# A change to a kernel

A Trainium2 kernel in raw Bass. Each change is traced through the code before it is run; then its result is given, and at the end why.

## The inputs

From the reference program:

~~~python
kernel_name = 'mk_adaln_d1_jaxref_r8_506a92'
~~~

The reference program's inputs, by name, type and shape:

~~~text
L0_attn_x: float32 [4, 512, 128]
L0_attn_wq: float32 [128, 1024]
L0_attn_wk: float32 [128, 256]
L0_attn_wv: float32 [128, 256]
L0_attn_wr: float32 [128, 64]
L0_attn_wo: float32 [1024, 128]
L0_ffn_w_router: float32 [128, 8]
L0_ffn_w_up: float32 [7, 128, 512]
L0_ffn_w_gate: float32 [7, 128, 512]
L0_ffn_w_down: float32 [7, 512, 128]
L0_ffn_ws_up: float32 [128, 512]
L0_ffn_ws_gate: float32 [128, 512]
L0_ffn_ws_down: float32 [512, 128]
L0_c: float32 [4, 128]
L0_wmod: float32 [128, 768]
~~~

## The kernel

This version passes the check below. Parts that the changes do not touch are left out, as marked.

~~~python
from contextlib import ExitStack
import concourse.bass as bass
from concourse import mybir
import numpy as np
F32 = mybir.dt.float32
F16 = mybir.dt.float16
U32 = mybir.dt.uint32
ALU = mybir.AluOpType
ACT = mybir.ActivationFunctionType
AX_X = mybir.AxisListType.X
P = 128
B, T, DIM = 4, 512, 128
H, KV, HD, NODES = 16, 4, 64, 4
TB = T // P
NT = B * TB
NH = B * H
STEPS = NH * TB
HALF = HD // 2
SPAN = 8
PAIRS = H // 2
GROUP = H // KV
E, HID = 8, 512
SORTED = (B * T + (E - 1) * (P - 1)) // P
ROW = DIM + 2
TOKENS = B * T
UNITS, PIECES, PIECE = E, 6, 256
BIG = 32768.0
# ... lines 28 to 31 left out
EPS = 1e-5
def block_kernel(nc, x, wq, wk, wv, wr, wo, w_router, w_up, w_gate, w_down, ws_up, ws_gate, ws_down,
                 c, wmod, inv_freq, out):
    ctx = ExitStack()
    with ctx:
        def sb(name, shape, dt=F32):
            return ctx.enter_context(nc.sbuf_tensor(name, shape, dt))
        def sem(name):
            return ctx.enter_context(nc.semaphore(name))
        ctx.enter_context(nc.allow_non_contiguous_dma(reason="small transposed loads"))
        psum = ctx.enter_context(nc.psum_tensor("psum", [P, 8, 512], F32))
        bank = [psum[:, i, :] for i in range(8)]
        bank16 = [b_.bitcast(F16) for b_ in bank]
        psM = bank[7]
        ident = sb("ident", [P, P])
# ... lines 47 to 49 left out
        before = sb("before", [P, P], F16)
        ones16 = sb("ones16", [P, P], F16)
        ones = sb("ones", [P, P])
# ... lines 53 to 62 left out
        w_rt = sb("w_rt", [P, E])
# ... lines 64 to 66 left out
        mod = sb("mod", [P, 6, B])
# ... lines 68 to 70 left out
        garow = sb("garow", [P, B, DIM])
        x1 = sb("x1", [P, NT, DIM])
        stats = sb("stats", [P, NT, 6])
        mv = sb("mv", [P, NT, 2])
        ve = sb("ve", [P, NT])
# ... lines 76 to 82 stand in the diff
        code = sb("code", [P, NS, 2])
        cgap = sb("cgap", [P, NS])
        codes4 = code[:, :, :].rearrange("p (t h) s -> p t h s", h=H)
        gaps3 = cgap[:, :].rearrange("p (t h) -> p t h", h=H)
        arena = sb("arena", [P, 14336])
# ... lines 88 to 111 left out
        accs = sb("accs", [P, 4, T])
        acc = [accs[:, g, :] for g in range(4)]
        accT = accT_flat.rearrange("p (u j t) -> p u j t", u=3, j=TB)
        v_b = sb("v_b", [P, 3, TB, HD])
        yT = sb("yT", [P, PAIRS, T])
        yT_flat = yT[:, :, :].rearrange("p c t -> p (c t)")
        w_mod = probs[:, :, :].rearrange("p g t -> p (g t)")[:, 0:6 * DIM]
        xn = pcs_flat.rearrange("p (t d) -> p t d", d=DIM)
# ... lines 120 to 122 left out
        es = acc[0][:, :].rearrange("p (a s) -> p a s", s=2)
        lmax = acc[1][:, :].rearrange("p (k a) -> p k a", k=2)
# ... lines 125 to 129 left out
        prod = yT_flat[:, 0:NS * 2 * NODES].rearrange("p (a s n) -> p a s n", s=2, n=NODES)
        wst = sb("wst", [P, PIECE])
        whl = sb("whl", [P, 2, PIECE], F16)
        halves_d = nc.dram_tensor("weight_halves", [UNITS, P, 2, 3, HID], F16, kind="Internal").ap()
        xs_d = nc.dram_tensor("sorted_rows", [SORTED * P + TOKENS, ROW], F32, kind="Internal").ap()
        yt_d = nc.dram_tensor("expert_rows", [TOKENS + SORTED * P, DIM], F32, kind="Internal").ap()
        w_sh = R[0][:, :, :, :, :].rearrange("p t e j d -> p (t e j d)").bitcast(F16).rearrange(
# ... lines 137 to 143 stand in the diff
        probs_flat = probs[:, :, :].rearrange("p g t -> p (g t)")
        hidden = [probs_flat[:, 512 * i:512 * (i + 1)] for i in range(2)]
        gateb = [probs_flat[:, 1024 + 512 * i:1536 + 512 * i] for i in range(2)]
        hid16 = [probs_flat[:, 2048 + 512 * i:2560 + 512 * i].bitcast(F16).rearrange("p (l n) -> p l n", l=2)
# ... lines 148 to 152 left out
        counts, below, first, place = [red_flat[:, i:i + n] for i, n in ((0, E), (8, E), (16, E), (24, NT))]
# ... lines 154 to 157 left out
        rl = sb("rl", [P, NT, E])
        rr = sb("rr", [P, 4, NT, E])
        rm = sb("rm", [P, 4, NT])
        one16 = rr[:, 3, :, :].rearrange("p t e -> p (t e)").bitcast(F16)[:, 0:(NT + 1) * E].rearrange(
            "p (t e) -> p t e", e=E)
# ... lines 163 to 173 stand in the diff
            sg0 sg1 sg2 sg3 sg4 sg5 xt_mm xt_hi xt_lo hf_mm gu_mm silu_done hid_done hid_hi hid_lo down_mm sh_mul sh_add
            y_row y_out0 y_out1 y_out2 y_out3 back0 back1 back2 back3 b_mul fin_done""".split()
        S = {n: sem(n) for n in names}
# ... lines 177 to 200 left out
        def turn_bank(what):
            return bank[4 + turn_of[what] % 3]
        def wait_turn(eng, what):
# ... lines 204 to 209 stand in the diff
            if k < 2:
                src = (ws_up, ws_gate)[k] if m == 0 else (w_up, w_gate)[k][m - 1]
                src = src[:, half * PIECE:(half + 1) * PIECE]
            else:
                src = (ws_down if m == 0 else w_down[m - 1])[half * PIECE:(half + 1) * PIECE, :].rearrange(
# ... lines 215 to 217 left out
        def _(sp):
# ... lines 219 to 236 left out
            def load_piece(i):
                src = piece(i // PIECES, i % PIECES)[0]
                dst = wst[:, :] if i % PIECES < 4 else wst[:, :].rearrange("p (c n) -> p c n", c=2)
# ... lines 240 to 254 left out
                    load_piece(i)
            sp.wait_ge(S["w_out"], 16 * UNITS * PIECES)
# ... lines 257 to 265 stand in the diff
                t0, t1 = 4 * g, min(4 * g + 4, SORTED)
                sp.dma_start(xrows[:, t0:t1, :], xs_d[t0 * P:t1 * P, :].rearrange("(t p) c -> p t c", p=P)
                             ).then_inc(S[f"sg{g}"], 16)
            for r in range(4):
                sp.wait_ge(S[f"y_out{r}"], 16 * ((SORTED - r + 3) // 4))
# ... lines 271 to 279 left out
        def _(pool):
# ... lines 281 to 318 left out
            def rotate(n, part):
                u, tiles, h = n % 2, slice(n // H * TB, n // H * TB + TB), n % H
# ... lines 321 to 395 left out
        def _(act):
            act.wait_ge(S["c_in"], 32)
            act.activation(c_e[:, :], c_t[:, :], ACT.Exp, scale=-1.0).then_inc(S["c_exp"], 1)
# ... lines 399 to 415 stand in the diff
            act.wait_ge(S["l_sub"], 1)
            act.activation(ew[:, :], ew[:, :], ACT.Exp).then_inc(S["l_exp"], 1)
            act.preload_act_table(ACT.Sin)
# ... lines 419 to 423 left out
            for i, (kind, half) in enumerate(((0, 0), (0, 1), (1, 0), (1, 1), (2, 0), (2, 1))):
                act.wait_ge(S["mk_t"], i + 1)
                act.activation(mk[0:HD, half * 2:half * 2 + 2, kind, :],
                               bank16[(0, 1, 2, 3, 6, 0)[i]][0:HD, :].rearrange("p (b t) -> p b t", b=2), ACT.Copy,
                               scale=BIG).then_inc(S["mk_ev"], 1)
            def trigonometry(j):
                sine, cosine = [trig[:, j % 2, i, :, :, :, :].rearrange("p h t s f -> p (h t s f)") for i in range(2)]
                act.wait_ge(S["ang_abs"], 2 * j + 2)
                act.activation(sine, sine, ACT.Sin).then_inc(S["trig_done"], 1)
                act.activation(cosine, cosine, ACT.Sin, scale=-1.0, bias=half_pi[:, 0:1]).then_inc(S["trig_done"], 1)
                act.preload_act_table(ACT.Exp)
            trigonometry(0)
            def keep_qk(i):
                n, tb = i // TB, i % TB
# ... lines 438 to 448 left out
            def exponentials(k):
# ... lines 450 to 454 left out
                for e in range(2):
                    area = score_area(k, e)
                    act.wait_ge(S["negmax_done"], 2 * k + e + 1)
                    act.activation((expB if e else expA)[:, k % (4 if e else 3), 0:w], area, ACT.Exp,
                                   bias=negmax[k % 4][:, e:e + 1], accum_out=den[k % 4][:, e:e + 1]
                                   ).then_inc(S["exp_done"], 1)
            def weigh_a(k):
# ... lines 462 to 465 left out
                act.activation(acc[k % 4][:, 0:w], expA[:, k % 3, 0:w], ACT.Copy, scale=coef[k % 4][:, 0:1]
                               ).then_inc(S["wa_done"], 1)
            def keep_y(p):
                act.wait_ge(S["pv_done"], p + 1)
                if p >= PAIRS:
                    act.wait_ge(S["wo_mm"], p // PAIRS)
                act.activation(yT[:, p % PAIRS, :], psM[:, :], ACT.Copy).then_inc(S["y_ev"], 1)
# ... lines 473 to 512 stand in the diff
                    act.wait_ge(S["hid_done"], i - 1)
                act.activation(gateb[i % 2], bank[i % 2][:, :], ACT.Silu).then_inc(S["silu_done"], 1)
# ... lines 515 to 525 left out
            def expert_row(j):
# ... lines 527 to 529 left out
                act.activation(yrows[j % 4], bank[6 + j % 2][:, 0:P], ACT.Copy,
                               scale=xrows[:, j, DIM:DIM + 1]).then_inc(S["y_row"], 1)
# ... lines 532 to 542 left out
        def _(dve):
            dve.wait_ge(S["c_exp"], 1)
            dve.tensor_scalar(c_e[:, :], c_e[:, :], 1.0, None, ALU.add).then_inc(S["c_sum"], 1)
            dve.wait_ge(S["c_sum"], 1)
# ... lines 547 to 578 stand in the diff
            for j in range(2):
                dve.tensor_scalar(mod[:, 3 * j + 1, :], mod[:, 3 * j + 1, :], 1.0, None, ALU.add
                                  ).then_inc(S["mod_done"], 1)
            g_raw = mod[:, :, :].rearrange("p (j k) b -> p j k b", j=2)[:, :, 2, :]
            dve.tensor_scalar(gsign[:, :, :], g_raw, 0.0, 2.0, ALU.is_ge, ALU.mult).then_inc(S["mod_sign"], 1)
            dve.scalar_tensor_tensor(gmag[:, :, :], g_raw, -1.0, g_raw, ALU.mult, ALU.max).then_inc(S["mod_sign"], 1)
            dve.wait_ge(S["mod_sign"], 2)
            dve.tensor_scalar(gmag[:, :, :], gmag[:, :, :], 0.25, None, ALU.max).then_inc(S["mod_mag"], 1)
# ... lines 587 to 593 stand in the diff
                if b:
                    dve.wait_ge(S["ga_mm"], b)
                dve.tensor_scalar(gcol[:, :], ones[:, :], mod[:, 2, b:b + 1], None, ALU.mult).then_inc(S["gcol_done"], 1)
            dve.wait_ge(S["ga_mm"], B)
            dve.tensor_copy(garow[:, :, :].rearrange("p b d -> p (b d)"), psM[:, :]).then_inc(S["ga_ev"], 1)
            dve.wait_ge(S["lg_ev"], 2)
# ... lines 600 to 604 left out
                dve.tensor_tensor(gt[:, i, :], L[:, :, m], L[:, :, n], ALU.is_ge).then_inc(S["rank_s"], 1)
            dve.tensor_reduce(lmax[:, 0, :], L, AX_X, ALU.max).then_inc(S["l_max"], 1)
# ... lines 607 to 609 left out
                dve.tensor_tensor(sc[:, i, :], gt[:, a, :], gt[:, c_, :], op).then_inc(S["rank_m"], 1)
            dve.wait_ge(S["rank_m"], 4)
            for i, a, op in ((0, 2, ALU.add), (1, 0, ALU.subtract), (2, 3, ALU.subtract), (3, 5, ALU.add)):
                dve.tensor_tensor(sc[:, i, :], sc[:, i, :], gt[:, a, :], op).then_inc(S["rank_m"], 1)
            dve.wait_ge(S["rank_m"], 8)
            for n, (v, op) in enumerate(((1.5, ALU.is_gt), (0.5, ALU.is_gt), (-0.5, ALU.is_gt), (1.5, ALU.is_lt))):
                dve.tensor_scalar(M[:, :, n], sc[:, n, :], v, None, op).then_inc(S["l_mem"], 1)
            dve.wait_ge(S["l_mem"], 4)
            dve.tensor_copy(member16.rearrange("p (a n) -> p a n", n=NODES), M[:, :, :]).then_inc(S["mem16"], 1)
# ... lines 619 to 622 left out
            dve.tensor_tensor(sA[:, :, 1], M[:, :, 1], M[:, :, 0], ALU.is_gt).then_inc(S["sel_a"], 1)
            dve.tensor_tensor(sA[:, :, 2], M[:, :, 2], M[:, :, 3], ALU.mult).then_inc(S["sel_a"], 1)
            dve.tensor_copy(sA[:, :, 0:4:3], M[:, :, 0:4:3]).then_inc(S["sel_a"], 1)
            dve.wait_ge(S["sel_a"], 3)
            dve.tensor_scalar(sA[:, :, 3], sA[:, :, 3], 0.0, None, ALU.mult).then_inc(S["sel_a"], 1)
            dve.wait_ge(S["sel_a"], 4)
            dve.tensor_tensor(sB, M[:, :, :], sA, ALU.subtract).then_inc(S["sel_b"], 1)
# ... lines 630 to 642 stand in the diff
                a0, a1 = i * NS // 2, (i + 1) * NS // 2
                for e in range(2):
                    dve.tensor_tensor(prod[:, a0:a1, e, :], bank[4 + i][:, :].rearrange("p (a n) -> p a n", n=NODES),
                                      sel[:, a0:a1, e, :], ALU.mult).then_inc(S["pr_pos"], 1)
            dve.wait_ge(S["pr_pos"], 4)
            dve.tensor_reduce(slot[:, :, :], prod[:, :, :, :], AX_X, ALU.add).then_inc(S["slots_w"], 1)
            def angle_product(j, q):
                n0 = j * SPAN + q * CH
                t0, h0 = n0 // H * TB, n0 % H
# ... lines 652 to 659 left out
            def angle_turns(j, q, part):
                i = 2 * j + q + 1
                a_ = trig[:, j % 2, 0, q * CH:(q + 1) * CH, :, :, 0:RED].rearrange("p h t s f -> p (h t s) f")
                r_ = red[:, :, :]
# ... lines 664 to 688 left out
                    angle_turns(0, q, part)
            dve.wait_ge(S["l_exp"], 1)
# ... lines 691 to 702 stand in the diff
                dve.wait_ge(S["qk_mm"], n + 1)
                dve.wait_ge(S["trig_done"], 2 * (n // SPAN + 1))
                if n >= 1 and e == 0:
                    dve.wait_ge(S["add_done"], 2 * n)
                src = psM.rearrange("p (t j f) -> p t j f", t=TB, f=HALF)
# ... lines 708 to 725 left out
            def inverse_sums(k):
                dve.wait_ge(S["exp_done"], 2 * k + 2)
                dve.reciprocal(rden[k % 4][:, :], den[k % 4][:, :]).then_inc(S["rden_done"], 1)
            def weigh_b(k):
                w = (k % TB + 1) * P
                dve.wait_ge(S["wa_done"], k + 1)
                dve.scalar_tensor_tensor(acc[k % 4][:, 0:w], expB[:, k % 4, 0:w], coef[k % 4][:, 1:2], acc[k % 4][:, 0:w],
# ... lines 733 to 745 stand in the diff
                    row_max(k)
                if k >= 3:
                    weigh_b(k - 3)
                if 1 <= k <= STEPS:
# ... lines 750 to 754 left out
                i = n % SPAN * 3 + s - 1
                if s >= 1 and n // SPAN + 1 < NH // SPAN and i < len(angle_steps):
                    q, part = angle_steps[i]
                    if part < 0:
# ... lines 759 to 775 stand in the diff
            dve.tensor_tensor(rr[:, 1, :, :], rl[:, :, :], top, ALU.is_ge).then_inc(S["r_step"], 1)
            dve.tensor_tensor(rr[:, 0, :, :], rl[:, :, :], top, ALU.subtract).then_inc(S["r_sub"], 1)
            dve.wait_ge(S["r_step"], 2)
            dve.tensor_tensor(rr[:, 2, :, :], rr[:, 1, :, :], rank8[:, :].unsqueeze(1).to_broadcast([P, NT, E]),
                              ALU.mult).then_inc(S["r_step"], 1)
# ... lines 781 to 805 left out
            def shared_rows(b):
                rows = bank[6 + b % 2][:, :].rearrange("p (t d) -> p t d", t=TB)
# ... lines 808 to 814 left out
            def sorted_low(g):
                w = min(4, SORTED - 4 * g) * P
                cols = slice(4 * g * P, 4 * g * P + w)
# ... lines 818 to 823 stand in the diff
            dve.tensor_scalar(counts, ranks[:, NT, :], 1.0 / P, 0.5 - 0.5 / P, ALU.mult, ALU.add).then_inc(S["place_step"], 1)
            dve.wait_ge(S["place_step"], 1)
            dve.tensor_scalar(counts, counts, MAGIC, None, ALU.add).then_inc(S["place_step"], 1)
            dve.wait_ge(S["place_step"], 2)
            dve.tensor_scalar(counts, counts, MAGIC, None, ALU.subtract).then_inc(S["place_step"], 1)
# ... lines 829 to 862 left out
            for b in range(B):
                rows = back[:, b, :, :]
# ... lines 865 to 871 left out
        def _(pe):
            pe.wait_ge(S["c_silu"], 1)
            pe.wait_ge(S["c_in"], 32)
            for j in range(6):
                mm_ = pe.matmul(psM[:, j * B:(j + 1) * B], w_mod[:, j * DIM:(j + 1) * DIM], c_s[:, :],
# ... lines 877 to 889 stand in the diff
                pe.matmul(psM[:, b * DIM:(b + 1) * DIM], gcol[:, :], ident[:, :], start=True, stop=True
                          ).then_inc(S["ga_mm"], 1)
            pe.wait_ge(S["wr_in"], 32)
            for i in range(2):
                pe.wait_ge(S["h_ready"], 2 * i + 2)
# ... lines 895 to 928 left out
            for i, (kind, half) in enumerate(((0, 0), (0, 1), (1, 0), (1, 1), (2, 0), (2, 1))):
# ... lines 930 to 933 left out
                src = member16 if kind == 0 else sel16[:, kind - 1, :]
                dst = bank16[(0, 1, 2, 3, 6, 0)[i]]
# ... lines 936 to 944 left out
            def flip(i):
                n, tb = i // TB, i % TB
# ... lines 947 to 956 left out
            def scores(k):
                n, s = k // TB, k % TB
                u, r, w = n % 2, n % RING, (s + 1) * P
                rows = slice(s * P, w)
# ... lines 961 to 970 left out
            def prob_rows(k):
# ... lines 972 to 977 left out
                mm_.then_inc(S["pt_done"], 1)
            def values(p):
                pe.wait_ge(S["pt_ev"], 2 * TB * (p + 1))
                pe.wait_ge(S["prod_done"], 4 * min(NH, 2 * p + 6))
                for jb in range(TB):
                    for u in range(2):
# ... lines 984 to 997 stand in the diff
                for tb in range(TB):
                    for p in range(PAIRS):
                        mm_ = pe.matmul(psM[:, tb * P:(tb + 1) * P], yT[:, p, tb * P:(tb + 1) * P], w_o[:, p, :],
                                        start=(p == 0), stop=(p == PAIRS - 1))
                mm_.then_inc(S["wo_mm"], 1)
            flip(0)
            flip(1)
            for k in range(STEPS + 2 * TB):
                n, s = k // TB, k % TB
                if k < STEPS:
                    scores(k)
                if k + 2 < STEPS:
# ... lines 1010 to 1019 stand in the diff
                    project_value(n // GROUP + 1)
                if s == 2 and n % H == 2 and n > H:
                    attention_rows(n // H - 1)
                if s == 3 and n + 3 < NH:
                    pe.wait_ge(S["prod_done"], 4 * (n + 3))
                    if n >= 3:
                        pe.wait_ge(S["y_ev"], (n - 1) // 2)
                    pe.wait_ge(S["v_ev"], min(B * KV, n // GROUP + 2))
# ... lines 1028 to 1054 stand in the diff
                    mm_ = pe.matmul(out_[:, (t_ + 1) * E:(NT + 1) * E].rearrange("p (t e) -> p t e", e=E), ones16[:, :],
                                    one16[:, t_:t_ + 1, :].to_broadcast([P, NT - t_, E]), start=False, stop=t_ == NT - 1)
                mm_.then_inc(S["rank_mm"], 1)
            def three(dst, w, x_, start, stop):
# ... lines 1059 to 1065 left out
            def shared_gate_up(i):
                t_, c_ = i // TB, i % TB
# ... lines 1068 to 1074 stand in the diff
            def shared_down(i):
                t_, c_ = i // TB, i % TB
# ... lines 1077 to 1084 left out
                for tb in range(TB):
                    mm_ = three(bank[6 + t_ % 2][:, tb * P:(tb + 1) * P],
                                [hid16[i % 2][:, l, tb * P:(tb + 1) * P] for l in range(2)],
                                [w_sh[:, l, 2, c_ * P:(c_ + 1) * P] for l in range(2)], False, c_ == TB - 1 and tb == TB - 1)
                mm_.then_inc(S["down_mm"], 1)
# ... lines 1090 to 1096 stand in the diff
                    pe.wait_ge(S["xt_lo"], g - 1)
                for j in range(4 * g, min(4 * g + 4, SORTED)):
                    mm_ = pe.transpose(bank[4 + g % 2][:, j % 4 * P:(j % 4 + 1) * P], xrows[:, j, 0:DIM], ident[:, :])
# ... lines 1100 to 1102 left out
            def expert_gate_up(j, e):
# ... lines 1104 to 1106 left out
                rows = [xsT[:, l, j * P:(j + 1) * P] for l in range(2)]
# ... lines 1108 to 1184 left out
~~~

## The check

Each version is built for the chip and then run in the instruction-level simulator with its race detector on. The run must end, and the outputs must be finite and agree with the reference within bounds. A version can fail by a data race, a semaphore race, a deadlock, NaN or inf, wrong values, a read of memory that it has not written, or a refusal by the build. The simulator fills memory that was never written with NaN and refuses most reads of bytes that still belong to an earlier tile.

## Change 1, to the kernel above

~~~diff
--- before.py
+++ after.py
@@ -76,7 +76,7 @@
         sd = sb("sd", [P, NT])
         rs = sb("rs", [P, 3, NT])
         hT = sb("hT", [P, B * T])
-        h2 = hT[:, :].bitcast(F16).rearrange("p (l t) -> p l t", l=2)
+        h2 = hT[:, :].bitcast(F16).rearrange("p (b l t) -> p b l t", b=B, l=2)
         NS = NT * H
         slot = sb("slot", [P, NS, 2])
         wslot = sb("wslot", [P, NS, 2])
@@ -137,7 +137,7 @@
             "p (l k n) -> p l k n", l=2, k=3)
         w_ex = arena[:, 0:(E - 1) * 1536].bitcast(F16).rearrange("p (e l k n) -> p e l k n", l=2, k=3, n=HID)
         gcol4 = R[1][:, :, :, :, :].rearrange("p t e j d -> p (t e j d)")[:, 0:B * P].rearrange("p (b d) -> p b d", b=B)
-        h2T = accs[:, :, :].rearrange("p g t -> p (g t)")
+        h2T = arena[:, 6144:8192]
         hrows = yT_flat[:, 0:NT * ROW].rearrange("p (t c) -> p t c", c=ROW)
         xrows = QK_flat[:, 0:SORTED * ROW].rearrange("p (t c) -> p t c", c=ROW)
         xsT = mk[:, :, :, :].rearrange("p b k t -> p (b k t)")[:, 0:2 * SORTED * P].rearrange("p (l t) -> p l t", l=2)
@@ -163,11 +163,11 @@
         names = """c_in wr_in loaded x_in0 x_in1 x_in2 x_in3 out_done const_done ident_done
             mm_init mm_in0 mm_in1 mm_in2 c_exp c_sum c_rec c_silu mod_mm mod_raw mod_sign mod_mag mod_done
             gcol_done ga_mm ga_ev wq_scaled bn_s bn_a var_e std_dev rs_step xn_done xn_t h_ready
-            lg_mm lg_ev rank_s rank_m l_max l_sub l_exp l_mem mem16 sel_a sel_b sel_cp code_p code_e gap_done
-            codes_done pos_mm pr_pos slots_w mk_t mk_ev pr_w es_done es_sum l_rec w_done
+            lg_mm lg_ev rank_s rank_m l_max l_sub l_exp l_mem mem16 sel_a sel_b sel_cp code_step
+            codes_done pos_mm pr_pos slots_w mk_t mk_ev pr_w w_step w_done
             ang_mul ang_k ang_n ang_r1 ang_r2 ang_clamp ang_abs trig_done qk_mm prod_done add_done q_done kd_done
             k2_done kt_done k_done t_done t_ev v_mm v_ev scores_done negmax_done exp_done rden_done coef_done
-            wa_done acc_done pt_done pt_ev pv_done y_ev wo_mm att_done x1_done
+            wa_done acc_done pt_done pt_ev pv_done y_part y_ev wo_mm att_done x1_part x1_done
             r_mm r_ev r_step r_sub r_exp r_sum r_rec r_one r_pick rank_mm place_step
             place_done ids_step ids_done c_row h2_copy h2_low
             hr_t hr_ev tok_done sent gc_done gb_mm gb_ev zero_set zero_done w_in w_hi w_lo w_out sh_in ex_in
@@ -204,6 +204,7 @@
             i = turn_of[what] - 3
             if i >= 0:
                 eng.wait_ge(S["t_ev" if turns[i][0] == "t" else "pt_ev"], turns[i][1] + 1)
+        last_bank = turn_bank(("pt", STEPS - 3))
         block = ctx.enter_context(nc.Block())
         def piece(m, q):
             k, half = q // 2, q % 2
@@ -257,9 +258,12 @@
             sp.wait_ge(S["t_done"], TB * (NH - 1))
             sp.dma_start(w_sh[:, :, :, :], halves_d[0]).then_inc(S["sh_in"], 16)
             sp.wait_ge(S["prod_done"], 4 * NH)
-            for e in range(E - 1):
-                if e == 5:
+            for e in (0, 1, 2, 3, 6, 4, 5):
+                if e == 6:
                     sp.wait_ge(S["pv_done"], NH // 2)
+                elif e == 4:
+                    sp.wait_ge(S["hr_t"], B)
+                    sp.wait_ge(S["h2_low"], B)
                 sp.dma_start(w_ex[:, e, :, :, :], halves_d[e + 1]).then_inc(S["ex_in"], 16)
             sp.wait_ge(S["sent"], 16 * NT)
             for g in range((SORTED + 3) // 4):
@@ -399,17 +403,28 @@
             act.preload_act_table(ACT.Sqrt)
             act.wait_ge(S["wr_in"], 32)
             act.activation(w_qk[:, :, 0, :], w_qk[:, :, 0, :], ACT.Copy, scale=HD ** -0.5).then_inc(S["wq_scaled"], 1)
-            def norm(turn, which, dst):
+            def deviations(turn, t0, t1):
                 act.wait_ge(S["var_e"], turn + 1)
-                act.activation(sd[:, :], ve[:, :], ACT.Sqrt).then_inc(S["std_dev"], 1)
-                act.preload_act_table(ACT.Exp)
-                act.wait_ge(S["mod_done"], 3)
-                for b in range(B):
-                    act.wait_ge(S["xn_t"], turn * B + b + 1)
-                    act.activation(dst[:, b * T:(b + 1) * T], bank[b][:, :], ACT.Identity,
-                                   bias=mod[:, which, b:b + 1], scale=mod[:, which + 1, b:b + 1]
-                                   ).then_inc(S["h_ready"], 1)
-            norm(0, 0, hT)
+                act.activation(sd[:, t0:t1], ve[:, t0:t1], ACT.Sqrt).then_inc(S["std_dev"], 1)
+            def modulate(b, which, dst, src):
+                act.activation(dst[:, b * T:(b + 1) * T], src, ACT.Identity, bias=mod[:, which, b:b + 1],
+                               scale=mod[:, which + 1, b:b + 1]).then_inc(S["h_ready"], 1)
+            def second_rows(b):
+                act.wait_ge(S["xn_t"], B + b + 1)
+                modulate(b, 3, h2T, psM)
+                act.wait_ge(S["h_ready"], B + b + 1)
+                act.activation(h2[:, b, 0, :], h2T[:, b * T:(b + 1) * T], ACT.Copy).then_inc(S["h2_copy"], 1)
+            def token_rows(b):
+                act.wait_ge(S["hr_t"], b + 1)
+                act.activation(hrows[:, b * TB:(b + 1) * TB, 0:DIM],
+                               bank[4 + b if b < 3 else 3][:, :].rearrange("p (t d) -> p t d", t=TB),
+                               ACT.Copy).then_inc(S["hr_ev"], 1)
+            deviations(0, 0, NT)
+            act.preload_act_table(ACT.Exp)
+            act.wait_ge(S["mod_done"], 3)
+            for b in range(B):
+                act.wait_ge(S["xn_t"], b + 1)
+                modulate(b, 0, hT, bank[b][:, :])
             for i in range(2):
                 act.wait_ge(S["lg_mm"], i + 1)
                 act.activation(lg[:, i * 512:(i + 1) * 512], bank[4 + i][:, :], ACT.Copy).then_inc(S["lg_ev"], 1)
@@ -473,40 +488,50 @@
             keep_qk(0)
             for k in range(STEPS + 2 * TB):
                 n, s = k // TB, k % TB
-                if s == 0 and n % SPAN == 5 and n // SPAN + 1 < NH // SPAN:
-                    act.preload_act_table(ACT.Sin)
-                    trigonometry(n // SPAN + 1)
                 if k + 1 < STEPS:
                     keep_qk(k + 1)
                 if 0 <= k - 5 < STEPS:
                     move_pt(k - 5)
                 if 0 <= k - 2 < STEPS:
                     weigh_a(k - 2)
+                if s == 2 and n % SPAN == 5 and n // SPAN + 1 < NH // SPAN:
+                    if n // SPAN + 2 == NH // SPAN:
+                        act.preload_act_table(ACT.Sqrt)
+                        deviations(1, 0, NT - TB)
+                    act.preload_act_table(ACT.Sin)
+                    trigonometry(n // SPAN + 1)
                 if k < STEPS:
                     exponentials(k)
-                if s == 2 and n % 2 == 1 and n >= 3:
+                if s == 2 and n % 2 == 1 and 3 <= n < NH + 1:
                     keep_y((n - 3) // 2)
+                if (n, s) in ((NH - 2, 0), (NH - 2, 3), (NH, 1)):
+                    second_rows(((NH - 2, 0), (NH - 2, 3), (NH, 1)).index((n, s)))
+                if k == STEPS + 1:
+                    act.preload_act_table(ACT.Sqrt)
+                    act.wait_ge(S["t_done"], STEPS)
+                    for b in range(B):
+                        act.activation(gcol4[:, b, :], ones[:, :], ACT.Copy, scale=mod[:, 5, b:b + 1]
+                                       ).then_inc(S["gc_done"], 1)
                 if s == 2 and n % GROUP == 0 and n // GROUP + 1 < B * KV:
                     keep_value(n // GROUP + 1)
-            act.preload_act_table(ACT.Sqrt)
-            act.wait_ge(S["t_done"], STEPS)
-            for b in range(B):
-                act.activation(gcol4[:, b, :], ones[:, :], ACT.Copy, scale=mod[:, 5, b:b + 1]).then_inc(S["gc_done"], 1)
-            act.wait_ge(S["gb_mm"], 1)
-            act.wait_ge(S["x1_done"], B)
-            act.activation(garow[:, :, :].rearrange("p b d -> p (b d)"), bank[7][:, :], ACT.Copy).then_inc(S["gb_ev"], 1)
-            norm(1, 3, h2T)
-            for b in range(B):
-                cols = slice(b * T, (b + 1) * T)
-                act.wait_ge(S["h_ready"], B + b + 1)
-                act.activation(h2[:, 0, cols], h2T[:, cols], ACT.Copy).then_inc(S["h2_copy"], 1)
+            act.wait_ge(S["pv_done"], NH // 2 - 1)
+            act.wait_ge(S["y_part"], 1)
+            act.activation(yT[:, PAIRS - 1, 0:3 * P], psM[:, 0:3 * P], ACT.Copy).then_inc(S["y_part"], 1)
+            act.wait_ge(S["pv_done"], NH // 2)
+            act.activation(yT[:, PAIRS - 1, 3 * P:T], last_bank[:, 0:P], ACT.Copy).then_inc(S["y_ev"], 1)
+            deviations(2, NT - TB, NT)
+            act.preload_act_table(ACT.Exp)
+            token_rows(0)
+            second_rows(B - 1)
+            token_rows(1)
             act.wait_ge(S["r_sub"], 1)
             act.activation(rr[:, 0, :, :], rr[:, 0, :, :], ACT.Exp).then_inc(S["r_exp"], 1)
             act.preload_act_table(ACT.Silu)
-            for b in range(B):
-                act.wait_ge(S["hr_t"], b + 1)
-                act.activation(hrows[:, b * TB:(b + 1) * TB, 0:DIM], bank[b][:, :].rearrange("p (t d) -> p t d", t=TB),
-                               ACT.Copy).then_inc(S["hr_ev"], 1)
+            token_rows(2)
+            token_rows(3)
+            act.wait_ge(S["gb_mm"], 1)
+            act.wait_ge(S["x1_done"], B)
+            act.activation(garow[:, :, :].rearrange("p b d -> p (b d)"), bank[4][:, :], ACT.Copy).then_inc(S["gb_ev"], 1)
             def gate(i):
                 act.wait_ge(S["gu_mm"], i + 1)
                 if i >= 2:
@@ -547,32 +572,36 @@
             dve.reciprocal(c_s[:, :], c_e[:, :]).then_inc(S["c_rec"], 1)
             dve.wait_ge(S["c_rec"], 1)
             dve.tensor_tensor(c_s[:, :], c_s[:, :], c_t[:, :], ALU.mult).then_inc(S["c_silu"], 1)
-            def statistics(turn):
-                for t_ in range(NT):
-                    if turn == 0 and t_ % TB == 0:
-                        dve.wait_ge(S[f"x_in{t_ // TB}"], 16)
-                    dve.bn_stats(stats[:, t_, :], x1[:, t_, :]).then_inc(S["bn_s"], 1)
-                dve.wait_ge(S["bn_s"], (turn + 1) * NT)
-                for t_ in range(NT):
-                    dve.bn_aggr(mv[:, t_, :], stats[:, t_, :]).then_inc(S["bn_a"], 1)
-                dve.wait_ge(S["bn_a"], (turn + 1) * NT)
-                dve.tensor_scalar(ve[:, :], mv[:, :, 1], EPS, None, ALU.add).then_inc(S["var_e"], 1)
-            def normalize(turn):
+            def statistics(t_):
+                dve.bn_stats(stats[:, t_, :], x1[:, t_, :]).then_inc(S["bn_s"], 1)
+            def moments(turn, t_):
+                dve.wait_ge(S["bn_s"], turn * NT + t_ + 1)
+                dve.bn_aggr(mv[:, t_, :], stats[:, t_, :]).then_inc(S["bn_a"], 1)
+            def variances(turn, t0, t1):
+                dve.wait_ge(S["bn_a"], (NT if turn else 0) + t1)
+                dve.tensor_scalar(ve[:, t0:t1], mv[:, t0:t1, 1], EPS, None, ALU.add).then_inc(S["var_e"], 1)
+            def inverse_deviations(turn, t0, t1):
+                r_ = [rs[:, i, t0:t1] for i in range(3)]
                 dve.wait_ge(S["std_dev"], turn + 1)
-                dve.reciprocal(rs[:, 0, :], sd[:, :]).then_inc(S["rs_step"], 1)
+                dve.reciprocal(r_[0], sd[:, t0:t1]).then_inc(S["rs_step"], 1)
                 dve.wait_ge(S["rs_step"], 4 * turn + 1)
-                dve.tensor_tensor(rs[:, 1, :], rs[:, 0, :], rs[:, 0, :], ALU.mult).then_inc(S["rs_step"], 1)
+                dve.tensor_tensor(r_[1], r_[0], r_[0], ALU.mult).then_inc(S["rs_step"], 1)
                 dve.wait_ge(S["rs_step"], 4 * turn + 2)
-                dve.scalar_tensor_tensor(rs[:, 2, :], rs[:, 1, :], -0.5, ve[:, :], ALU.mult, ALU.mult
-                                         ).then_inc(S["rs_step"], 1)
+                dve.scalar_tensor_tensor(r_[2], r_[1], -0.5, ve[:, t0:t1], ALU.mult, ALU.mult).then_inc(S["rs_step"], 1)
                 dve.wait_ge(S["rs_step"], 4 * turn + 3)
-                dve.scalar_tensor_tensor(rs[:, 1, :], rs[:, 2, :], 1.5, rs[:, 0, :], ALU.add, ALU.mult
-                                         ).then_inc(S["rs_step"], 1)
+                dve.scalar_tensor_tensor(r_[1], r_[2], 1.5, r_[0], ALU.add, ALU.mult).then_inc(S["rs_step"], 1)
+            def normalize(turn, t0, t1):
                 dve.wait_ge(S["rs_step"], 4 * turn + 4)
-                for t_ in range(NT):
+                for t_ in range(t0, t1):
                     dve.tensor_scalar(xn[:, t_, :], x1[:, t_, :], mv[:, t_, 0:1], rs[:, 1, t_:t_ + 1],
                                       ALU.subtract, ALU.mult).then_inc(S["xn_done"], 1)
-            statistics(0)
+            for t_ in range(NT):
+                if t_ % TB == 0:
+                    dve.wait_ge(S[f"x_in{t_ // TB}"], 16)
+                statistics(t_)
+            for t_ in range(NT):
+                moments(0, t_)
+            variances(0, 0, NT)
             dve.wait_ge(S["mod_mm"], 1)
             dve.tensor_copy(mod[:, :, :].rearrange("p a b -> p (a b)"), psM[:, 0:6 * B]).then_inc(S["mod_raw"], 1)
             dve.wait_ge(S["mod_raw"], 1)
@@ -587,7 +616,8 @@
             dve.wait_ge(S["mod_mag"], 1)
             dve.scalar_tensor_tensor(g_raw, gsign[:, :, :], -1.0, gmag[:, :, :], ALU.add, ALU.mult
                                      ).then_inc(S["mod_done"], 1)
-            normalize(0)
+            inverse_deviations(0, 0, NT)
+            normalize(0, 0, NT)
             dve.wait_ge(S["ident_done"], 7)
             dve.wait_ge(S["mod_done"], 3)
             for b in range(B):
@@ -630,13 +660,13 @@
             dve.wait_ge(S["sel_b"], 1)
             for e, i in ((0, 0), (1, 1)):
                 dve.scalar_tensor_tensor(code[:, :, e], sel[:, :, e, i], -2.0, sel[:, :, e, i + 1], ALU.mult,
-                                         ALU.subtract).then_inc(S["code_p"], 1)
-            dve.wait_ge(S["code_p"], 2)
+                                         ALU.subtract).then_inc(S["code_step"], 1)
+            dve.wait_ge(S["code_step"], 2)
             for e, v in ((0, 0.5), (1, 1.5)):
-                dve.tensor_scalar(code[:, :, e], code[:, :, e], v, None, ALU.add).then_inc(S["code_e"], 1)
-            dve.wait_ge(S["code_e"], 2)
-            dve.tensor_tensor(lmax[:, 1, :], code[:, :, 0], code[:, :, 1], ALU.subtract).then_inc(S["gap_done"], 1)
-            dve.wait_ge(S["gap_done"], 1)
+                dve.tensor_scalar(code[:, :, e], code[:, :, e], v, None, ALU.add).then_inc(S["code_step"], 1)
+            dve.wait_ge(S["code_step"], 4)
+            dve.tensor_tensor(lmax[:, 1, :], code[:, :, 0], code[:, :, 1], ALU.subtract).then_inc(S["code_step"], 1)
+            dve.wait_ge(S["code_step"], 5)
             dve.reciprocal(cgap[:, :], lmax[:, 1, :]).then_inc(S["codes_done"], 1)
             for i in range(2):
                 dve.wait_ge(S["pos_mm"], i + 1)
@@ -691,12 +721,12 @@
             dve.tensor_tensor(prod[:, :, :, :], W.unsqueeze(2).to_broadcast([P, NS, 2, NODES]), sel[:, :, :, :],
                               ALU.mult).then_inc(S["pr_w"], 1)
             dve.wait_ge(S["pr_w"], 1)
-            dve.tensor_reduce(es[:, :, :], prod[:, :, :, :], AX_X, ALU.add).then_inc(S["es_done"], 1)
-            dve.wait_ge(S["es_done"], 1)
-            dve.tensor_tensor(lmax[:, 1, :], es[:, :, 0], es[:, :, 1], ALU.add).then_inc(S["es_sum"], 1)
-            dve.wait_ge(S["es_sum"], 1)
-            dve.reciprocal(lmax[:, 0, :], lmax[:, 1, :]).then_inc(S["l_rec"], 1)
-            dve.wait_ge(S["l_rec"], 1)
+            dve.tensor_reduce(es[:, :, :], prod[:, :, :, :], AX_X, ALU.add).then_inc(S["w_step"], 1)
+            dve.wait_ge(S["w_step"], 1)
+            dve.tensor_tensor(lmax[:, 1, :], es[:, :, 0], es[:, :, 1], ALU.add).then_inc(S["w_step"], 1)
+            dve.wait_ge(S["w_step"], 2)
+            dve.reciprocal(lmax[:, 0, :], lmax[:, 1, :]).then_inc(S["w_step"], 1)
+            dve.wait_ge(S["w_step"], 3)
             dve.tensor_tensor(wslot[:, :, :], es[:, :, :], lmax[:, 0, :].unsqueeze(2).to_broadcast([P, NS, 2]),
                               ALU.mult).then_inc(S["w_done"], 1)
             def products(n, e):
@@ -733,13 +763,44 @@
                                          ALU.mult, ALU.add).then_inc(S["acc_done"], 1)
             def residual(b):
                 dve.wait_ge(S["wo_mm"], b + 1)
-                rows = psM.rearrange("p (t d) -> p t d", t=TB) if b < B - 1 else psum[:, 0:TB, 0:DIM]
+                rows = psM.rearrange("p (t d) -> p t d", t=TB)
                 dve.tensor_tensor(rows, rows, garow[:, b:b + 1, :].to_broadcast([P, TB, DIM]), ALU.mult
                                   ).then_inc(S["att_done"], 1)
                 dve.wait_ge(S["att_done"], b + 1)
                 dve.tensor_tensor(x1[:, b * TB:(b + 1) * TB, :], rows, x1[:, b * TB:(b + 1) * TB, :], ALU.add
                                   ).then_inc(S["x1_done"], 1)
             angle_steps = [(q, part) for q in range(2) for part in range(-1, 6)]
+            def low_rows(b):
+                dve.wait_ge(S["h2_copy"], b + 1)
+                dve.tensor_tensor(h2[:, b, 1, :], h2T[:, b * T:(b + 1) * T], h2[:, b, 0, :], ALU.subtract
+                                  ).then_inc(S["h2_low"], 1)
+            def keep_logits(b):
+                dve.wait_ge(S["r_mm"], b + 1)
+                dve.tensor_copy(rl[:, b * TB:(b + 1) * TB, :].rearrange("p t e -> p (t e)"), psM[:, 0:TB * E]
+                                ).then_inc(S["r_ev"], 1)
+            def second_norm(n, s):
+                b = n // H - 1
+                if n % H == 3 and 0 <= b < B - 1:
+                    dve.wait_ge(S["x1_done"], b + 1)
+                    statistics(b * TB + s)
+                if n % H == 4 and 0 <= b < B - 1:
+                    moments(1, b * TB + s)
+                if (n, s) == (NH - 12, 1):
+                    variances(1, 0, NT - TB)
+                if (n, s) == (NH - 10, 0):
+                    inverse_deviations(1, 0, NT - TB)
+                if n >= NH - 3 and (n, s) in ((NH - 3, 3), (NH - 2, 2), (NH - 1, 1)):
+                    b = n - NH + 3
+                    dve.wait_ge(S["add_done"], 2 * NH)
+                    normalize(1, b * TB, (b + 1) * TB)
+                if (n, s) == (NH - 2, 1):
+                    low_rows(0)
+                if (n, s) == (NH - 2, 2):
+                    keep_logits(0)
+                if (n, s) == (NH - 1, 0):
+                    low_rows(1)
+                if (n, s) == (NH - 1, 1):
+                    keep_logits(1)
             for k in range(STEPS + 3):
                 n, s = k // TB, k % TB
                 if k < STEPS:
@@ -759,17 +820,35 @@
                         angle_product(n // SPAN + 1, q)
                     else:
                         angle_turns(n // SPAN + 1, q, part)
-            residual(B - 1)
+                second_norm(n, s)
+            low_rows(2)
+            keep_logits(2)
+            def last_residual(t0, t1, i):
+                rows, gates = psum[:, t0:t1, 0:DIM], garow[:, B - 1:B, :].to_broadcast([P, t1 - t0, DIM])
+                tiles = slice(NT - TB + t0, NT - TB + t1)
+                if i == 0:
+                    dve.wait_ge(S["y_part"], 3)
+                else:
+                    dve.wait_ge(S["wo_mm"], B)
+                dve.tensor_tensor(rows, rows, gates, ALU.mult).then_inc(S["att_done"], 1)
+                dve.wait_ge(S["att_done"], B + i)
+                dve.tensor_tensor(x1[:, tiles, :], rows, x1[:, tiles, :], ALU.add
+                                  ).then_inc(S["x1_done" if i else "x1_part"], 1)
+            last_residual(0, TB - 1, 0)
+            dve.wait_ge(S["x1_part"], 1)
+            for t_ in range(NT - TB, NT - 1):
+                statistics(t_)
+            for t_ in range(NT - TB, NT - 1):
+                moments(1, t_)
+            last_residual(TB - 1, TB, 1)
             dve.wait_ge(S["x1_done"], B)
-            statistics(1)
-            normalize(1)
-            for b in range(B):
-                cols = slice(b * T, (b + 1) * T)
-                dve.wait_ge(S["h2_copy"], b + 1)
-                dve.tensor_tensor(h2[:, 1, cols], h2T[:, cols], h2[:, 0, cols], ALU.subtract).then_inc(S["h2_low"], 1)
-            dve.wait_ge(S["r_mm"], 1)
-            dve.tensor_copy(rl[:, :, :].rearrange("p t e -> p (t e)"), bank[4][:, 0:NT * E]).then_inc(S["r_ev"], 1)
-            dve.wait_ge(S["r_ev"], 1)
+            statistics(NT - 1)
+            moments(1, NT - 1)
+            variances(2, NT - TB, NT)
+            inverse_deviations(2, NT - TB, NT)
+            normalize(2, NT - TB, NT)
+            keep_logits(B - 1)
+            dve.wait_ge(S["r_ev"], B)
             dve.tensor_reduce(rm[:, 0, :], rl[:, :, :], AX_X, ALU.max).then_inc(S["r_step"], 1)
             dve.wait_ge(S["r_step"], 1)
             top = rm[:, 0, :].unsqueeze(2).to_broadcast([P, NT, E])
@@ -818,6 +897,7 @@
                 dve.wait_ge(S["xt_hi"], g + 1)
                 dve.tensor_tensor(xsT[:, 1, cols], bank[4 + g % 2][:, 0:w], xsT[:, 0, cols], ALU.subtract
                                   ).then_inc(S["xt_lo"], 1)
+            low_rows(B - 1)
             hidden_row(0)
             ranks = bank[5][:, 0:(NT + 1) * E].rearrange("p (t e) -> p t e", e=E)
             dve.wait_ge(S["rank_mm"], 1)
@@ -877,13 +957,25 @@
                                 start=True, stop=True)
             mm_.then_inc(S["mod_mm"], 1)
             pe.wait_ge(S["ident_done"], 7)
-            def norm_rows(turn):
-                for b in range(B):
-                    pe.wait_ge(S["xn_done"], turn * NT + (b + 1) * TB)
-                    for tb in range(TB):
-                        mm_ = pe.transpose(bank[b][:, tb * P:(tb + 1) * P], xn[:, b * TB + tb, :], ident[:, :])
-                    mm_.then_inc(S["xn_t"], 1)
-            norm_rows(0)
+            def norm_rows(turn, b, dst):
+                pe.wait_ge(S["xn_done"], turn * NT + (b + 1) * TB)
+                for tb in range(TB):
+                    mm_ = pe.transpose(dst[:, tb * P:(tb + 1) * P], xn[:, b * TB + tb, :], ident[:, :])
+                mm_.then_inc(S["xn_t"], 1)
+            def router(b):
+                pe.wait_ge(S["h_ready"], B + b + 1)
+                for tb in range(TB):
+                    t_ = b * TB + tb
+                    mm_ = pe.matmul(psM[:, tb * E:(tb + 1) * E], h2T[:, t_ * P:(t_ + 1) * P], w_rt[:, :],
+                                    start=True, stop=True)
+                mm_.then_inc(S["r_mm"], 1)
+            def token_rows(b):
+                for tb in range(TB):
+                    mm_ = pe.transpose(bank[4 + b if b < 3 else 3][:, tb * P:(tb + 1) * P],
+                                       h2T[:, b * T + tb * P:b * T + (tb + 1) * P], ident[:, :])
+                mm_.then_inc(S["hr_t"], 1)
+            for b in range(B):
+                norm_rows(0, b, bank[b])
             pe.wait_ge(S["mod_raw"], 1)
             for b in range(B):
                 pe.wait_ge(S["gcol_done"], b + 1)
@@ -984,14 +1076,26 @@
                         mm_ = pe.matmul(psM[u * HD:(u + 1) * HD, jb * P:T], v_b[:, p // 2 % 3, jb, :],
                                         accT[:, (2 * p + u) % 3, jb, jb * P:T], start=(jb == 0), stop=(jb == TB - 1))
                 mm_.then_inc(S["pv_done"], 1)
-            def last_rows(p0, p1):
+            def last_values(first):
+                p = NH // 2 - 1
+                pe.wait_ge(S["pt_ev"], STEPS - (1 if first else 0))
+                if first:
+                    pe.wait_ge(S["r_ev"], B - 1)
+                cols = slice(0, 3 * P) if first else slice(3 * P, T)
+                dst = psM if first else last_bank
+                for jb in range(TB - 1 if first else TB):
+                    for u in range(2):
+                        lo = jb * P if first else 3 * P
+                        mm_ = pe.matmul(dst[u * HD:(u + 1) * HD, lo - (0 if first else 3 * P):cols.stop - (0 if first else 3 * P)],
+                                        v_b[:, p // 2 % 3, jb, :], accT[:, (2 * p + u) % 3, jb, lo:cols.stop],
+                                        start=(jb == 0), stop=(jb == (TB - 2 if first else TB - 1)))
+                mm_.then_inc(S["y_part" if first else "pv_done"], 1)
+            def last_rows(p0, p1, t0, t1):
                 for p in range(p0, p1):
-                    pe.wait_ge(S["y_ev"], PAIRS * (B - 1) + p + 1)
-                    for tb in range(TB):
+                    for tb in range(t0, t1):
                         mm_ = pe.matmul(bank[tb][:, 0:P], yT[:, p, tb * P:(tb + 1) * P], w_o[:, p, :],
                                         start=(p == 0), stop=(p == PAIRS - 1))
-                if p1 == PAIRS:
-                    mm_.then_inc(S["wo_mm"], 1)
+                return mm_
             def attention_rows(b):
                 pe.wait_ge(S["y_ev"], PAIRS * (b + 1))
                 pe.wait_ge(S["prod_done"], 4 * min(NH, H * (b + 1) + 5))
@@ -1010,10 +1114,28 @@
                     flip(k + 2)
                 if 0 <= k - 4 < STEPS:
                     prob_rows(k - 4)
+                if (n, s) in ((NH - 2, 0), (NH - 2, 3), (NH, 0)):
+                    b = ((NH - 2, 0), (NH - 2, 3), (NH, 0)).index((n, s))
+                    pe.wait_ge(S["prod_done"], 4 * NH)
+                    pe.wait_ge(S["y_ev"], NH // 2 - 1 if b == 2 else NH // 2 - 2)
+                    if b == 1:
+                        pe.wait_ge(S["r_ev"], 1)
+                    norm_rows(1, b, psM)
+                if (n, s) in ((NH - 2, 2), (NH - 1, 1), (NH, 2)):
+                    router(((NH - 2, 2), (NH - 1, 1), (NH, 2)).index((n, s)))
                 if k == STEPS + 1:
                     pe.wait_ge(S["exp_done"], 2 * STEPS)
-                    last_rows(0, PAIRS - 1)
-                if s == 2 and n % 2 == 1 and n >= 3:
+                    last_rows(0, PAIRS - 1, 0, TB)
+                if k == STEPS + TB:
+                    last_values(True)
+                    last_values(False)
+                    pe.wait_ge(S["y_part"], 2)
+                    last_rows(PAIRS - 1, PAIRS, 0, TB - 1).then_inc(S["y_part"], 1)
+                    pe.wait_ge(S["y_ev"], NH // 2)
+                    last_rows(PAIRS - 1, PAIRS, TB - 1, TB).then_inc(S["wo_mm"], 1)
+                if (n, s) == (NH - 1, 2):
+                    pe.wait_ge(S["r_ev"], 2)
+                if s == 2 and n % 2 == 1 and 3 <= n < NH + 1:
                     values((n - 3) // 2)
                 if s == 2 and n % GROUP == 0 and n // GROUP + 1 < B * KV:
                     pe.wait_ge(S["prod_done"], 4 * (n + 3))
@@ -1028,27 +1150,20 @@
                     if n % H == 2 and n > H:
                         pe.wait_ge(S["x1_done"], n // H)
                     project(n + 3)
-            last_rows(PAIRS - 1, PAIRS)
-            pe.wait_ge(S["acc_done"], STEPS)
-            pe.wait_ge(S["y_ev"], NH // 2)
+            for b in range(B - 1):
+                token_rows(b)
+            norm_rows(1, B - 1, psM)
+            router(B - 1)
+            pe.wait_ge(S["x1_done"], B)
+            token_rows(B - 1)
+            pe.wait_ge(S["hr_ev"], 1)
             for b in range(B):
                 pe.wait_ge(S["gc_done"], b + 1)
-                mm_ = pe.matmul(bank[7][:, b * DIM:(b + 1) * DIM], gcol4[:, b, :], ident[:, :], start=True, stop=True)
+                mm_ = pe.matmul(bank[4][:, b * DIM:(b + 1) * DIM], gcol4[:, b, :], ident[:, :], start=True, stop=True)
             mm_.then_inc(S["gb_mm"], 1)
-            pe.wait_ge(S["x1_done"], B)
-            norm_rows(1)
-            for t_ in range(NT):
-                pe.wait_ge(S["h_ready"], B + t_ // TB + 1)
-                mm_ = pe.matmul(bank[4][:, t_ * E:(t_ + 1) * E], h2T[:, t_ * P:(t_ + 1) * P], w_rt[:, :],
-                                start=True, stop=True)
-            mm_.then_inc(S["r_mm"], 1)
-            for b in range(B):
-                for tb in range(TB):
-                    mm_ = pe.transpose(bank[b][:, tb * P:(tb + 1) * P], h2T[:, b * T + tb * P:b * T + (tb + 1) * P],
-                                       ident[:, :])
-                mm_.then_inc(S["hr_t"], 1)
             def ranks():
                 pe.wait_ge(S["r_one"], 1)
+                pe.wait_ge(S["hr_ev"], 2)
                 out_ = bank[5][:, 0:(NT + 1) * E]
                 pe.matmul(out_, before[:, :], one16[:, :, :].rearrange("p t e -> p (t e)"), start=True, stop=False)
                 for t_ in range(NT):
@@ -1068,7 +1183,7 @@
                 pe.wait_ge(S["hr_ev"], B)
                 pe.wait_ge(S["h2_low"], t_ + 1)
                 free_gates(i)
-                rhs = [h2[:, l, t_ * T:(t_ + 1) * T] for l in range(2)]
+                rhs = [h2[:, t_, l, :] for l in range(2)]
                 for dst, k in ((bank[i % 2], 1), (bank[2 + i % 2], 0)):
                     mm_ = three(dst[:, :], [w_sh[:, l, k, c_ * P:(c_ + 1) * P] for l in range(2)], rhs, True, True)
                 mm_.then_inc(S["gu_mm"], 1)
@@ -1090,7 +1205,7 @@
             def sorted_columns(g):
                 pe.wait_ge(S[f"sg{g}"], 16)
                 if g == 0:
-                    pe.wait_ge(S["r_ev"], 1)
+                    pe.wait_ge(S["gb_ev"], 1)
                 elif g == 1:
                     pe.wait_ge(S["place_done"], 1)
                 else:
~~~

### Trace

1. Hunks in order.
- `h2` becomes `(b l t)`.
- `h2T` moves from `accs` to `arena[:, 6144:8192]`.
- Semaphore names are merged (`code_step`, `w_step`) or added (`y_part`, `x1_part`).
- `last_bank = turn_bank(("pt", STEPS - 3))` is new.
- SP loads `w_ex` in the order 0,1,2,3,6,4,5 with new waits.
- Act: `norm` is split, and second-norm work moves into the main loop.
- Vector: statistics are split into pieces, with `second_norm` in the loop and `last_residual` in two parts.
- PE: `norm_rows`, `router`, `token_rows`, `last_values` and a split `last_rows`, all on `psM` and banks 3 to 6.

2. Sizes. B=4, T=512, NT=16, NH=64, TB=4, STEPS=256, PAIRS=8, SPAN=8. One `w_ex` expert takes 1536 fp32 words. Expert 4 covers 6144:7680 and expert 5 covers 7680:9216, so `h2T` (6144:8192) lies on experts 4 and 5. Expert 6 covers 9216:10752. The SP waits `hr_t >= B` and `h2_low >= B` precede e=4 and e=5. Readers of `h2T` are the router, `token_rows` on PE, the Act copy into h2, and the `low_rows` subtraction. PE finishes the router for b before `token_rows` for b, and matmuls complete in order, so `hr_t` = 4 covers both. `low_rows` follows `h2_copy`. All readers are covered.

3. What occupies arena 6144:8192 before? The layout lines 88 to 111 are left out. The old order loaded e=0..4 after `prod_done >= 4*NH`, and 5 and 6 after `pv_done`. So words 0:7680 were free at `prod_done` = 256, while 7680:10752 waited on the last values. `h2T` columns 7680:8192 belong to the old expert 5, and are block b=3, 1536:2048 of `h2T`. Blocks 0 to 2 are 6144:7680. `second_rows(3)` runs after Act waits `pv_done >= NH//2`, which matches the old condition. Blocks 0 to 2 are written after `xn_t`, whose PE path waits `prod_done >= 4*NH`. That closes the region.

4. xn lies on `pcs_flat`. Vector waits `add_done >= 2*NH` before `normalize(1, ...)` at (61,3). Can all products be done by then? `project(n+3)` is issued at s=3, n=60 for head 63. Vector's products run ahead in lines left out. The PE wait `prod_done >= 4*(n+3)` at (60,3) needs heads up to 62. At (61,3) Vector must already have issued head 63's products, else its own wait never ends. PE waits `prod_done >= 4*NH` at (62,0). The products appear to be scheduled at n+2 within trip n, by head, and values waits `prod_done, 4*min(NH, 2p+6)` at n=2p+3, that is 4(n+3), consistent with products of head n+2 done at n. `add_done` increments (`2*n` at head n, e=0) may belong to pool. Head 63's products would be issued around trips n=60 to 61, so the wait can be met; the exact placement is not printed.

5. psM sequence near the end on PE. At (62,0) `norm_rows(1,0,psM)` waits `y_ev >= 30`. values(p) runs at n=2p+3, s=2: n=61 gives p=29, whose y is `y_ev` 30. Act runs `keep_y(29)` at (61,2), before `second_rows(0)`. Sound. Does residual(2) use psM? `attention_rows(2)` is at n%16==2, n=50, and x1 is waited on before `project(53)`. Closed.

6. (62,2): `router(0)` waits `h_ready >= 5`. Act modulates at (62,0). Vector's `keep_logits(0)` at (62,2) gives `r_ev` 1. `low_rows(0)` at (62,1) waits `h2_copy` 1, which Act does at (62,0). (62,3): PE waits `r_ev` 1, then `norm_rows(1,1)`, needing `xn_done >= 16+8`. Vector normalizes b=1 at (62,2) after `keep_logits(0)`. Is there a cycle? Vector at (62,2) waits `r_mm` 1 from PE (62,2), which waits on Act (62,0). Act's place in trip k=248 follows `exponentials(248)`, needing `negmax_done` from Vector trip 248, earlier than 249. No cycle.

7. (63,1): `router(1)` waits `h_ready` 6, from Act (62,3), k=251, after `exponentials(251)`. Vector `keep_logits(1)` is at (63,1), and normalizing b=2 is at the same trip; in `second_norm` the normalize branch comes first. PE (63,2) waits `r_ev` 2 before values(30). Act `keep_y(30)` is at (63,2). values(30) waits `pt_ev >= 8*31 = 248`. move_pt(k-5) at k=254 gives 250 moved in total; the old text has the same wait at the same trip. Act (63,2) issues move_pt(249) before `keep_y(30)`, and PE issues prob_rows(250) before values. Closed.

8. (64,0), k=256: `norm_rows(1,2,psM)` waits `y_ev` 31 and `xn_done` 16+12, from Vector (63,1). Act `second_rows(2)` is at (64,1), k=257. PE `router(2)` at (64,2), k=258, waits `h_ready` 7. Between them, at k=257, PE runs `last_rows(0,7,0,TB)`, writing banks 0 to 3 after `exp_done >= 512`. It dropped its per-p `y_ev` wait. It reads yT[p] for p=0..6, needing `y_ev` 24+7 = 31, which PE already awaited at (64,0). Closed. Banks 0 to 3 hold scores; negmax readers precede `exp_done`.

9. Vector loop covers k to 258, (64,2); after it come `low_rows(2)` and `keep_logits(2)`, giving `r_ev` 3. PE at k=STEPS+TB=260: `last_values(True)` waits `pt_ev >= 255` and `r_ev >= 3`. It uses jb 0..2 and columns up to 384. Does it need step 255's transposed tiles? Head 63 rows s=3 give columns 384:512, so columns below 384 come from steps up to 254. PE's loop at k=260 does nothing after; `prob_rows(255)` is k=259. Act's move_pt(255) is k=260. Fine if increments come from one engine in step order; `pt_ev` reaching 255 means steps 0..254 when a single in-order engine moves them (`move_pt` on Act). Closed.

10. `last_bank` is the turn bank of step 253. `last_values(False)` waits `pt_ev >= 256`, so its content was evacuated. Do steps 254 and 255 use the other two turn banks, or some later turn reuse it? Turns are 3 banks in cyclic order; the last three turns are pt 253, 254, 255 as flips end earlier. All are evacuated by `pt_ev` 256 in any case. Output partitions `u*HD`, columns 0:128, legal.

11. Act tail: waits `pv_done >= 31` and `y_part >= 1`, copies 384 columns, `y_part` 2. PE waits `y_part >= 2`, `last_rows(7, 0..2)` gives 3. Vector waits 3. The increments are in a strict chain PE, Act, PE: no semaphore race. Act then waits `pv_done` 32, copies, `y_ev` 32. PE waits it and runs the tile-3 rows, `wo_mm` 4. Does `start=(p==0)` across p=0..6 then later p=7 survive? Banks 0 to 3 are each one group, untouched in between. Closed.

12. Bank 3 collision: `last_residual(0,3)` touches banks 0 to 2, while PE writes bank 3. Distinct. Then PE runs `token_rows(0..2)` into banks 4,5,6, one of which is `last_bank`. Token transposes must not overwrite `last_bank` before Act reads it: PE waited `y_ev` 32. Closed. psM for `norm_rows(1,3)`: its Act y copy is also complete.

13. Act order: `deviations(2, ...)` waits `var_e >= 3`, which Vector supplies after `x1_done >= 4`, needing `wo_mm` 4, needing Act's `y_ev`, earlier. `token_rows(0)`, `second_rows(3)` (`xn_t` 8), fine. The `h_ready` self-wait of 8 is fine. PE `router(3)` writes psM after `h_ready` 8, when Act's read is done. Vector `keep_logits(3)` waits `r_mm` 4. PE then waits `x1_done` 4 and runs `token_rows(3)` into bank 3. `x1_done` counts: residual b=0..2 and the last give 4.

14. `deviations(1)` on Act at (53,2), k=214: n%8==5, n//8=6, 6+2=8. It waits `var_e >= 2`; Vector's variances at (52,1), k=209. sd columns 0:12. `rs_step` counts 4, 8, 12 and `std_dev` 1, 2, 3 agree. `inverse_deviations(1)` at (54,0). `bn_a` wait for turn 1: 16+12 = 28; moments at n=20,36,52 by s. At (52,1), though, only moments for b=2, s=0 and 1 are issued, since n=52 gives n%16==4, b=2. So by (52,1), `bn_a` holds 16+4+4+2 = 26, and Vector waits for 28.

15. Check of that: NH-12 = 52; `moments(1, b*TB+s)` for n=52 is issued at s=0,1,2,3. `variances(1, 0, 12)` waits `bn_a >= (NT) + 12 = 28`. The two remaining increments come from Vector itself at (52,2) and (52,3), behind the wait. Is any other `bn_a` incremented? Only `moments` does so in the printed lines. For b: n//H-1 with H=16: n=52 gives 3-1=2, and 2<3 holds. n%H = 52-48 = 4. So Vector blocks itself in trip 209, unless k=n*TB+s is shifted; the loop has `n, s = k // TB, k % TB`, and `second_norm(n, s)` uses them unshifted.

16. The other counts: `statistics` at n=19,35,51 give `bn_s` 16+12 before n=52, so `moments` waits are met. Turn 0 gives `bn_a` 16 exactly. Nothing raises it to 28 by trip 209. Act then waits for `var_e` 2, and PE stops on Vector: every engine stalls.

17. Remaining places. `h2` in `(b l t)` is used consistently in `low_rows` and `shared_gate_up`. `gb_mm` into bank 4 waits `hr_ev` 1, and ranks into bank 5 waits 2. `sorted_columns(0)` waits `gb_ev`. No earlier fault appears.

18. Forecast: the slot and bank moves hold up, but `variances(1, 0, NT - TB)` at trip (52,1) waits for `bn_a` 28 when only 26 increments precede it on the same in-order queue, and the other two follow it. This is certain on every schedule, so the run should stop in a deadlock.

Verdict before the run: it deadlocks (chance of passing: 4 in 100).

### Result

The version deadlocked.

~~~text
DeadlockException: Deadlock detected!
simulate(): machine quiescent with 32 timeline(s) still parked — deadlock:
  core 0 I-14557: parked on SemWait { wait: SyncWait { sync_type: semaphore, id: 183, ant_name: Some("acc_done"), wait_mode: sem_ge_imm, wait_value: Some(208), wait_reg: None }, receive_overhead_ns: 12 }
  core 0 I-1790: parked on SemWait { wait: SyncWait { sync_type: semaphore, id: 180, ant_name: Some("rden_done"), wait_mode: sem_ge_imm, wait_value: Some(210), wait_reg: None }, receive_overhead_ns: 35 }
  core 0 I-327: parked on SemWait { wait: SyncWait { sync_type: semaphore, id: 177, ant_name: Some("scores_done"), wait_mode: sem_ge_imm, wait_value: Some(432), wait_reg: None }, receive_overhead_ns: 0 }
[cut]
~~~

## Trying a fix

Steps 14 and 15 found it. Trip 209's `weigh_b(206)` leaves `acc_done` at 207 and `inverse_sums(208)` `rden_done` at 209, below the parked 208 and 210. The cut message does not show `bn_a`. `variances` must follow trip (52,3)'s `moments` and precede Act's (53,2) wait.

~~~diff
--- before.py
+++ after.py
@@ -786,5 +786,5 @@
                 if n % H == 4 and 0 <= b < B - 1:
                     moments(1, b * TB + s)
-                if (n, s) == (NH - 12, 1):
+                if (n, s) == (NH - 12, 3):
                     variances(1, 0, NT - TB)
                 if (n, s) == (NH - 10, 0):
~~~

At (52,3) the fourth `moments` call comes first in `second_norm`, so `bn_a` reaches 28 without help from later code. Act needs `var_e` 2 only at (53,2), three trips later, and `inverse_deviations(1, ...)` stands at (54,0), so both still follow. The main risk is a fault hidden behind trip 209: the `add_done` wait at (61,3), overlap in the left-out arena layout, or the long tail. The printed counts there agree. Chance of passing: 82 in 100.

The patched version passed the check.

The run confirms that with `variances` at (52,3) the check ends and passes; the patched version was not run on a chip. The patch cures the fault: the wait stays and its 28 increments now come first. It gives up no move of the change, and adds no wait. The tries guessed at left-out lines in placing `inverse_sums(208)` in trip 209. The try's "The printed counts there agree" says too much: the arena layout is left out, and so is where `add_done` is incremented.

## Why change 1 failed

The rule is that a wait cannot be met by increments that stand behind it on the same in-order queue. It comes from the code's counts, with the Trainium skill's strict FIFO for VectorE.

Before the change, `statistics(turn)` issued all the `bn_aggr` calls of a turn ahead of its `bn_a` wait.

A chip would hang too (not run), since the skill lists unsatisfiable semaphore waits as a cause of hangs.

The trace in hindsight. The forecast was right. Steps 14 and 15 decided it.

Step 6 is false in "after `keep_logits(0)`": at (62,2) the `normalize` branch stands first in `second_norm`, as step 7 says of (63,1).

Step 1 is false in "all on `psM` and banks 3 to 6": `last_rows` writes `bank[tb]`, banks 0 to 3, as step 8 says, and the first norm's `norm_rows(0, b, bank[b])` writes banks 0 to 3 as well.

Step 16's "Act then waits for `var_e` 2" is likely false. That wait stands at k=214, while `weigh_a(209)` at trip 211 uses `coef`, which likely depends on the `rden_done` 210 wait that is parked.

Steps 3, 4, 9 and 10 lean on left-out lines: the arena's earlier users, the placing of the products, `move_pt`'s body and the turn list. The patched version keeps those moves and passes, which settles them for the simulator only.

To carry over. When a straight run of instructions is spread over the trips of a loop, check each wait on the same in-order queue again. Of that queue's own increments, count only those that stand ahead of the wait; those later in the same trip or in trips still to come cannot meet it.
